# A change to a kernel

A Trainium2 kernel in raw Bass. Each change is traced through the code before it is run; then its result is given, and at the end why.

## The inputs

From the reference program:

~~~python
kernel_name = 'mk_adaln_attn_ffn_d1_seqx_r8_8ddb86'
~~~

The reference program's inputs, by name, type and shape:

~~~text
x: float32 [4, 256, 256]
fside_BxSxS_0: float32 [4, 256, 256]
cond_512: float32 [4, 64]
L0_cond_w: float32 [256]
L0_cond_u: float32 [256]
L0_attn_W_in: float32 [256, 256]
L0_attn_b_in: float32 [256]
L0_attn_W_gate: float32 [256, 256]
L0_attn_b_gate: float32 [256]
L0_attn_forget_lambda: float32 [256]
L0_cond2_w: float32 [256]
L0_cond2_u: float32 [256]
L0_ffn_w_router: float32 [8, 256]
L0_ffn_wg: float32 [8, 640, 256]
L0_ffn_wu: float32 [8, 640, 256]
L0_ffn_wd: float32 [8, 256, 640]
L0_ffn_sg: float32 [2, 640, 256]
L0_ffn_su: float32 [2, 640, 256]
L0_ffn_sd: float32 [2, 256, 640]
~~~

## The kernel

This version passes the check below. Parts that the changes do not touch are left out, as marked.

~~~python
from contextlib import ExitStack
import numpy as np
import concourse.bass as bass
from concourse import mybir
ALU = mybir.AluOpType
ACT = mybir.ActivationFunctionType
F32 = mybir.dt.float32
I32 = mybir.dt.int32
U32 = mybir.dt.uint32
AX_X = mybir.AxisListType.X
P = 128
B, T, C = 4, 256, 256
TD = 64
E, NSH, I = 8, 2, 640
CC = C // P
NTOK = B * T
TT = NTOK // P
TB = T // P
IC = I // P
GU = 2 * I
WCOLS = CC * GU + IC * C
DOWN = CC * GU
NTILES = 2 * TT + E - 1
NPAD = NTILES + 1
SEG = T + 1
W1 = CC * SEG + 1
BEFORE_PROJECT = 6
BEFORE_BETA = 8
NPAR = 7 * CC
RES = 4
ROW = C + 4
LIM = 30.0
EXP_LIM = float(np.exp(np.float32(LIM)))
def build(nc, ctx, xT, fT_d, cond, params, winT, wgateT, wrT, wall, slots, out):
    def sem(name):
        return ctx.enter_context(nc.semaphore(name))
    s_const_in = sem("const_in")
    s_f0_in = sem("f0_in")
    s_frest_in = sem("frest_in")
    s_x0_in = sem("x0_in")
    s_xrest_in = sem("xrest_in")
    s_attnw_in = sem("attnw_in")
    s_shared_in = sem("shared_in")
# ... lines 44 to 58 left out
    s_par3 = sem("par3")
    s_cond_s = sem("cond_s")
    s_cond_t = sem("cond_t")
    s_decay_f = sem("decay_f")
    s_sc_ok = sem("sc_ok")
    s_df = sem("df")
# ... lines 65 to 78 left out
    s_eu1 = sem("eu1")
    s_euv0 = sem("euv0")
    s_euv1 = sem("euv1")
    s_d0 = sem("d0")
    s_d1 = sem("d1")
    s_sc0 = sem("sc0")
    s_sc1 = sem("sc1")
    s_fb0 = sem("fb0")
    s_fb1 = sem("fb1")
    s_sum0 = sem("sum0")
    s_sum1 = sem("sum1")
    s_den0 = sem("den0")
    s_den1 = sem("den1")
    s_th0 = sem("th0")
    s_th1 = sem("th1")
    s_z0 = sem("z0")
    s_z1 = sem("z1")
    s_gate_r = sem("gate_r")
    s_gate_i = sem("gate_i")
    s_thr = sem("thr")
    s_thi = sem("thi")
    s_al = sem("al")
    s_sq = sem("sq")
    s_om = sem("om")
    s_beta = sem("beta")
    s_xb0 = sem("xb0")
    s_xb = sem("xb")
    s_h = sem("h")
    s_x1 = sem("x1")
    s_x2t = sem("x2t")
    s_lgt = sem("lgt")
# ... lines 110 to 159 left out
    def sb(name, shape, dt=F32):
        return ctx.enter_context(nc.sbuf_tensor("sb_" + name, shape, dt))
    WE = sb("weights", [P, E + NSH, WCOLS])
    Z1 = sb("z_first", [P, CC, T])
    X1T = sb("x1_t", [P, CC, T])
    X2T = sb("x2_t", [P, CC, T])
    XR = sb("x2_rows", [P, TT, ROW])
    IDENT2 = sb("ident_twice", [P, P])
    BASE = sb("base_rows", [P, TB, C])
    ACTS = sb("shared_act", [P, NSH, IC, T])
    TG = sb("tanh_gate", [P, 2, T])
    TGG = sb("gate_times_tanh", [P, 2, T])
    WIN = sb("w_in", [P, 2, CC, C])
    WR = sb("w_router", [P, CC, E])
    IDENT = sb("ident", [P, P])
    TRI = sb("tri", [P, P])
    ONES = sb("ones", [P, T])
    ZROW = sb("zero_row", [P, ROW])
    COND = sb("cond", [P, B, TD])
    PAR = sb("params", [P, 96])
    XS = sb("slot_rows", [P, 2, ROW])
    XST = sb("slot_x_t", [P, 2, CC, P])
    WT = sb("slot_weight", [P, NPAD])
    WM = sb("slot_weight_tmp", [P, NPAD])
    TK = sb("slot_token", [P, NPAD])
    TI = sb("slot_token_idx", [P, 2], U32)
    LG = sb("neg_logits", [P, TT, E])
    SC = sb("scores", [P, TT, E])
    MX = sb("top8", [P, TT, E])
    IX = sb("top8_idx", [P, TT, E], U32)
    IXF = sb("top2_idx", [P, 2, TT])
    OH = sb("onehot", [P, 2, TT, E])
    SEL = sb("chosen", [P, TT, E])
    TOT = sb("tile_totals", [P, E, TT])
    INC = sb("running_totals", [P, E, TT])
    POS = sb("positions", [P, E, TT])
    CMP = sb("compare", [P, NPAD, E])
    NT = sb("tiles_of_expert", [P, E])
    CT = sb("tiles_up_to", [P, E])
    ST = sb("first_slot", [P, E])
    SLF = sb("slot_f", [P, 2 * TT])
    SLI = sb("slot_idx", [P, 2 * TT], U32)
    EJF = sb("tile_expert", [P, NPAD])
    EJI = sb("tile_expert_i", [P, NPAD], I32)
    WS = sb("weight_sum", [P, TT])
    IOE = sb("iota_e", [P, TT, E])
    IO128 = sb("iota_128", [P, E, E])
    IOJ = sb("iota_tiles", [P, NPAD, E])
    MASK = sb("scan_mask", [P, E, TT])
    col = {}
    at = 0
    for name, n in (("w", 4), ("u", 4), ("bias", 4), ("lam", 2), ("hb", 4), ("ew", 4), ("dec0", 4),
                    ("sc", 2), ("lt", 2), ("ls", 2), ("ls2", 2), ("lp", 2), ("la", 2), ("lq", 2), ("lm", 2),
                    ("ct", 4), ("ctt", 4), ("df", 4), ("os", 4), ("op", 4), ("dec", 16), ("eps", 1), ("one", 1)):
        col[name] = (at, n)
        at += n
    assert at <= 96
    def par(name, i=0, n=None):
        a, k = col[name]
        return PAR[:, a + i:a + i + (k if n is None else n)]
    late = WE[:, RES:E, :].rearrange("p e n -> p (e n)")
    used = [0]
    def carve(region, at, n):
        a = at[0]
        at[0] += n
        return region[:, a:a + n]
    EK = carve(late, used, 2 * W1).rearrange("p (k w) -> p k w", k=2)
    EU = [carve(late, used, 2 * CC * T).rearrange("p (k n) -> p k n", k=2) for _ in range(2)]
    D = [carve(late, used, W1) for _ in range(2)]
    SF = carve(late, used, 2 * W1).rearrange("p (k w) -> p k w", k=2)
    SBK = carve(late, used, 2 * W1).rearrange("p (k w) -> p k w", k=2)
    TH = carve(late, used, CC * T)
    THR = carve(late, used, CC * T)
    THI = carve(late, used, CC * T)
    AL = carve(late, used, W1)
    XB = carve(late, used, W1)
    H = carve(late, used, W1)
    BT = THR
    assert used[0] <= (E - 1 - RES) * WCOLS
    XA = carve(late, used, CC * NTOK).rearrange("p (c n) -> p c n", c=CC)
    FA = carve(late, used, CC * NTOK).rearrange("p (c n) -> p c n", c=CC)
    assert used[0] <= (E - RES) * WCOLS
    used2 = [0]
    dead = WE[:, E, :]
    SG = carve(dead, used2, I)
    GA = carve(dead, used2, I)
    GAT = carve(dead, used2, I)
    YB = carve(dead, used2, 2 * C).rearrange("p (b n) -> p b n", b=2)
    def data(w1):
        return w1[:, 1:W1].rearrange("p (c t) -> p c t", c=CC)[:, :, 0:T]
    def two(a):
        return a.rearrange("p (c t) -> p c t", c=CC)
    PS = ctx.enter_context(nc.psum_tensor("ps", [P, 8, 512], F32))
    flat = PS[:, :, :].rearrange("p b n -> p (b n)")
# ... lines 254 to 257 left out
    LOGC = TB * E
    CUMC, TOTC = 64, 64 + TT * E
    block = ctx.enter_context(nc.Block())
    @block.sync
    def _(sp):
        rows = "(c p) n -> p c n"
        fv, xv = fT_d.rearrange(rows, p=P), xT.rearrange(rows, p=P)
        sp.dma_start(FA[:, :, 0:T], fv[:, :, 0:T]).then_inc(s_f0_in, 16)
        sp.dma_start(XA[:, :, 0:T], xv[:, :, 0:T]).then_inc(s_x0_in, 16)
        sp.dma_start(WIN[:, 0, :, :], winT.rearrange(rows, p=P)).then_inc(s_attnw_in, 16)
        sp.dma_start(WIN[:, 1, :, :], wgateT.rearrange(rows, p=P)).then_inc(s_attnw_in, 16)
        sp.dma_start(WR[:, :, :], wrT.rearrange(rows, p=P)).then_inc(s_attnw_in, 16)
        sp.dma_start(FA[:, :, T:], fv[:, :, T:]).then_inc(s_frest_in, 16)
        sp.dma_start(XA[:, :, T:], xv[:, :, T:]).then_inc(s_xrest_in, 16)
        for j in range(NSH):
            sp.dma_start(WE[:, E + j, :], wall[E + j]).then_inc(s_shared_in, 16)
        sp.wait_ge(s_zrow, 2)
        slot_v = slots.rearrange("(j p) c -> p j c", p=P)
        sp.dma_start(slot_v, ZROW[:, :].unsqueeze(1).to_broadcast([P, NPAD, ROW])).then_inc(s_slots_init, 16)
        sp.dma_start(out[NTOK:NTOK + P, :], ZROW[:, 0:C]).then_inc(s_out_stored, 16)
        for e in range(RES):
            sp.dma_start(WE[:, e, :], wall[e]).then_inc(s_early_in, 16)
        out_v = out[0:NTOK, :].rearrange("(b t p) c -> p b t c", b=B, p=P)
        with sp.Fori(1, B - 1) as n:
            sp.wait_ge(s_base, n)
            sp.dma_start(out_v[:, bass.ds(n - 1, 1), :, :], BASE[:, :, :].unsqueeze(1)).then_inc(s_out_stored, 16)
        sp.wait_ge(s_x1, B)
        sp.dma_start(WE[:, E - 1, :], wall[E - 1]).then_inc(s_late_in, 16)
        sp.wait_ge(s_z1, B)
        for e in range(RES, E - 1):
            sp.dma_start(WE[:, e, :], wall[e]).then_inc(s_late_in, 16)
        sp.wait_ge(s_base, B - 1)
        sp.dma_start(out_v[:, B - 2, :, :], BASE[:, :, :]).then_inc(s_out_stored, 16)
        sp.wait_ge(s_rows_done, 16 * 2 * TT)
        tiles = slots.rearrange("(j p) c -> p j c", p=P)
        xs = (s_xs_a, s_xs_b)
        for t in range(2):
            sp.dma_start(XS[:, t, :], tiles[:, t, :]).then_inc(xs[t], 16)
        sp.wait_ge(s_base, B)
        sp.dma_start(out_v[:, B - 1, :, :], BASE[:, :, :]).then_inc(s_out_stored, 16)
        with sp.Fori(1, NPAD // 2) as h:
            for p in range(2):
                t = sp.snap(2 * h + p)
                sp.wait_ge(s_xt_done, t - 1)
                sp.wait_ge(s_w_done, t - 1)
                sp.dma_start(XS[:, p:p + 1, :], tiles[:, bass.ds(t, 1), :]).then_inc(xs[p], 16)
    @block.gpsimd
    def _(pool):
# ... lines 306 to 309 left out
        g.memset(IDENT2[:, :], 0.0).then_inc(s_consts, 1)
        pool.wait_ge(s_consts, 4)
        g.affine_select(out=IDENT[:, :], in_=IDENT[:, :], compare_op=ALU.not_equal, fill=1.0, base=0,
                        pattern=[[-1, P]], channel_multiplier=1).then_inc(s_ident_ok, 1)
        g.affine_select(out=IDENT2[:, :], in_=IDENT2[:, :], compare_op=ALU.not_equal, fill=2.0, base=0,
                        pattern=[[-1, P]], channel_multiplier=1).then_inc(s_ident_ok, 1)
        g.affine_select(out=TRI[:, :], in_=TRI[:, :], compare_op=ALU.is_ge, fill=0.0, base=0,
                        pattern=[[1, P]], channel_multiplier=-1).then_inc(s_tri0, 1)
        exact = dict(allow_small_or_imprecise_dtypes=True)
        g.iota(ZROW[:, ROW - 1:ROW], [[0, 1]], base=NTOK, channel_multiplier=1, **exact).then_inc(s_zrow, 2)
        g.iota(XR[:, :, ROW - 1], [[P, TT]], base=0, channel_multiplier=1, **exact).then_inc(s_tokc, 1)
# ... lines 321 to 323 left out
        g.memset(MASK[:, :, :], 1.0).then_inc(s_seps, 1)
        pool.wait_ge(s_seps, 1)
        g.memset(MASK[:, :, 0:1], 0.0).then_inc(s_tri1, 1)
        pool.wait_ge(s_par3, 2)
        g.tensor_tensor(par("ls"), par("ls"), par("lt"), ALU.mult).then_inc(s_par3, 1)
        pool.wait_ge(s_par3, 3)
        g.tensor_tensor(par("ls2"), par("ls"), par("ls"), ALU.mult).then_inc(s_par3, 1)
        pool.wait_ge(s_par3, 4)
        g.tensor_scalar(par("lp"), par("ls2"), 1.0 / 17, 1.0 / 15, ALU.mult, ALU.add).then_inc(s_par3, 1)
        step = 5
        for k in (13, 11, 9, 7, 5, 3, 1):
            pool.wait_ge(s_par3, step)
            g.tensor_tensor(par("lp"), par("lp"), par("ls2"), ALU.mult).then_inc(s_par3, 1)
            pool.wait_ge(s_par3, step + 1)
            g.tensor_scalar(par("lp"), par("lp"), 1.0 / k, None, ALU.add).then_inc(s_par3, 1)
            step += 2
        pool.wait_ge(s_par3, step)
        g.tensor_tensor(par("lp"), par("lp"), par("ls"), ALU.mult).then_inc(s_par3, 1)
        pool.wait_ge(s_par3, step + 1)
        g.tensor_scalar(par("lp"), par("lp"), -8.0, None, ALU.mult).then_inc(s_par3, 1)
        g.tensor_scalar(par("lm"), par("lam"), 0.0, -4.0, ALU.max, ALU.mult).then_inc(s_par3, 1)
        pool.wait_ge(s_par3, step + 3)
        g.tensor_tensor(par("sc"), par("lp"), par("lm"), ALU.add).then_inc(s_sc_ok, 1)
        pool.wait_ge(s_sl_done, 1)
        pool.wait_ge(s_xrc, 1)
        pool.wait_ge(s_xr, B)
        pool.wait_ge(s_slots_init, 16)
        for k in range(2):
            for tt in range(TT):
                j = k * TT + tt
                g.indirect_dma_start(slots, bass.IndirectOffsetOnAxis(SLI[:, j:j + 1], axis=0),
                                     XR[:, tt, :], None).then_inc(s_rows_done, 16)
        def accumulate(t, p, first=False):
            pool.wait_ge(s_y_done, t + 1)
            if not first:
                pool.wait_ge(s_acc, 16 * t)
            pool.sem_inc(s_turn, 1)
            pool.wait_ge(s_out_stored, 16 * (B + 1))
            g.indirect_dma_start(out, bass.IndirectOffsetOnAxis(TI[:, p:p + 1], axis=0), YB[:, p, :],
                                 None, compute_op=ALU.add).then_inc(s_acc, 16)
        accumulate(0, 0, first=True)
        with pool.Fori(0, NTILES // 2) as h:
            for k in range(2):
                accumulate(2 * h + (1 + k), (1 + k) % 2)
        pool.wait_ge(s_acc, 16 * NTILES)
    def tokens(tile, n):
        return tile[:, :, n * T:(n + 1) * T] if isinstance(n, int) else tile[:, :, bass.ds(n * T, T)]
    def first(n):
        return isinstance(n, int) and n == 0
    def column(name, n, i=0):
        a, _ = col[name]
        return PAR[:, a + i + n:a + i + n + 1] if isinstance(n, int) else PAR[:, bass.ds(n + (a + i), 1)]
    @block.scalar
    def _(act):
        a = nc.scalar
        act.dma_start(PAR[:, 0:NPAR], params).then_inc(s_const_in, 16)
        act.dma_start(COND[:, :, :], cond.partition_broadcast(P)).then_inc(s_const_in, 16)
        def keys(n, n1):
            act.wait_ge(s_kmin, n1)
            a.activation(data(EK[:, 0, :]), data(EK[:, 1, :]), ACT.Exp).then_inc(s_ek, 1)
        def decays(n, n1, L):
            for cc in range(CC):
                last = a.activation(D[L][:, 1 + cc * SEG:1 + cc * SEG + T], ONES[:, :], ACT.Copy,
                                    scale=column("dec", n, (L * CC + cc) * B))
            last.then_inc((s_d0, s_d1)[L], 1)
        def exp_uk(n, n1, L):
            for cc in range(CC):
                last = a.activation(EU[L][:, 0, cc * T:(cc + 1) * T], tokens(FA, n)[:, cc, :], ACT.Exp,
                                    bias=par("u", L * CC + cc, 1))
            last.then_inc((s_eu0, s_eu1)[L], 1)
        def next_keys(n, n1):
            n2 = n + 2 if isinstance(n, int) else act.snap(n + 2)
            keys(n1, n2)
            decays(n1, n2, 0)
            exp_uk(n1, n2, 0)
        def tanh_x(n, n1):
            if first(n):
                act.wait_ge(s_x0_in, 16)
            else:
                act.wait_ge(s_xrest_in, 16)
            a.activation(two(TH), tokens(XA, n), ACT.Tanh, scale=0.5).then_inc(s_th0, 1)
        def invert(n, n1, L):
            act.wait_ge((s_den0, s_den1)[L], n1)
            if L == 1:
                act.wait_ge(s_xb0, n1)
            a.activation(Z1[:, :, :], two(EU[L][:, 0, :]), ACT.Ln).then_inc((s_ln0, s_ln1)[L], 1)
            act.wait_ge((s_ln0, s_ln1)[L], n)
            a.activation(Z1[:, :, :], Z1[:, :, :], ACT.Exp, scale=-1.0).then_inc((s_rc0, s_rc1)[L], 1)
        def gates(n, n1):
            act.wait_ge(s_gate_r, n1)
# ... lines 414 to 423 left out
            for cc in range(CC):
                last = a.activation(THI[:, cc * T:(cc + 1) * T], psI[:, cc * T:(cc + 1) * T], ACT.Tanh,
                                    scale=0.5, bias=par("hb", cc, 1))
            last.then_inc(s_thi, 1)
            act.wait_ge(s_al, n1)
            a.activation(two(BT), data(AL), ACT.Square).then_inc(s_sq, 1)
            act.wait_ge(s_sq, n1)
            a.activation(BT, BT, ACT.Identity, scale=-1.0, bias=par("one")).then_inc(s_om, 1)
        def beta(n, n1):
            act.wait_ge(s_om, n1)
            a.activation(BT, BT, ACT.Sqrt, bias=par("eps")).then_inc(s_beta, 1)
        def tanh_x1(n, n1):
            act.wait_ge(s_x1, n1)
            a.activation(two(TH), X1T[:, :, :], ACT.Tanh, scale=0.5).then_inc(s_th1, 1)
        def rows(n, n1):
            act.wait_ge(s_x2t, n1)
            dst = XR[:, 2 * n:2 * n + 2, 0:C] if isinstance(n, int) else XR[:, bass.ds(2 * n, 2), 0:C]
            a.copy(dst, psR.rearrange("p (t c) -> p t c", t=TB)).then_inc(s_xr, 1)
        def base_rows(m, m1):
            act.wait_ge(s_down_done, m1)
            act.wait_ge(s_out_stored, 16 * m1)
            a.activation(BASE[:, :, :].rearrange("p t c -> p (t c)"), psB, ACT.Copy,
                         scale=0.5).then_inc(s_base, 1)
        def tanh_gate(m, c):
            act.wait_ge(s_gu_done, m * (NSH * IC) + (c + 1))
            if c >= 2:
                act.wait_ge(s_act_done, m * (NSH * IC) + (c - 1))
            a.activation(TG[:, c % 2, :], PS[:, c % 4, 0:T], ACT.Tanh, scale=0.5).then_inc(s_tg_done, 1)
        act.wait_ge(s_const_in, 32)
        a.activation(par("ew"), par("w"), ACT.Exp).then_inc(s_par0, 1)
        act.wait_ge(s_par0, 1)
        a.activation(par("dec0"), par("ew"), ACT.Exp, scale=-1.0).then_inc(s_par1, 1)
        keys(0, 1)
        act.wait_ge(s_cond_s, 1)
        a.activation(par("ctt"), par("ct"), ACT.Tanh, scale=0.5).then_inc(s_cond_t, 1)
        act.wait_ge(s_thr_lam, 1)
        a.activation(par("lt"), par("la"), ACT.Exp, scale=-1.0).then_inc(s_par2, 1)
        act.wait_ge(s_decay_f, 1)
        act.wait_ge(s_ones_ok, 1)
        decays(0, 1, 0)
        exp_uk(0, 1, 0)
        decays(0, 1, 1)
        exp_uk(0, 1, 1)
        tanh_x(0, 1)
        act.wait_ge(s_sc_ok, 1)
        gates(0, 1)
        beta(0, 1)
        tanh_x1(0, 1)
        next_keys(0, 1)
        def batch(n, n1, m, last):
            rows(m, n)
# ... lines 475 to 489 left out
            if last:
                act.wait_ge(s_lg, B)
                a.activation(SC[:, :, :], LG[:, :, :], ACT.Exp).then_inc(s_r_e, 1)
            else:
                next_keys(n, n1)
            base_rows(m, n)
        with act.Fori(1, B - 1) as n:
            n1 = act.snap(n + 1)
            batch(n, n1, act.snap(n - 1), False)
        batch(B - 1, B, B - 2, True)
        rows(B - 1, B)
        for c in range(NSH * IC):
            tanh_gate(B - 1, c)
        def slot_x(t, p):
            act.wait_ge(s_xt_done, t + 1)
            act.wait_ge(s_at_done, t - 1)
            act.wait_ge(s_up_done, t - 1)
            a.copy(XST[:, p, :, :].rearrange("p c n -> p (c n)"), psX).then_inc(s_xst_done, 1)
        def silu(t, p, first):
            act.wait_ge(s_gate_done, t + 1)
            if not first:
                act.wait_ge(s_ga_done, t)
            a.activation(SG, psGU[p][:, 0:I], ACT.Silu).then_inc(s_sg_done, 1)
        def act_t(t):
            act.wait_ge(s_at_done, t + 1)
            a.copy(GAT, psA).then_inc(s_att_done, 1)
# ... lines 516 to 518 left out
        base_rows(B - 1, B)
        silu(0, 0, True)
        with act.Fori(0, NTILES // 2) as h:
            for k in range(2):
# ... lines 523 to 525 left out
                slot_x(t + 1, 1 - p)
                silu(t, p, False)
        act_t(NTILES - 1)
    @block.vector
    def _(dve):
        v = nc.vector
        for row in (EK[:, 0, :], EK[:, 1, :], D[0], D[1], AL, XB):
            v.memset(row[:, 0:W1:SEG], 0.0)
        v.memset(par("eps"), 1e-6)
        v.memset(par("one"), 1.0)
        v.memset(ONES[:, :], 1.0).then_inc(s_ones_ok, 1)
        def key_min(n, n1):
            dve.wait_ge(s_f0_in if first(n) else s_frest_in, 16)
            v.tensor_scalar(data(EK[:, 1, :]), tokens(FA, n), LIM, None, ALU.min).then_inc(s_kmin, 1)
        key_min(0, 1)
        dve.wait_ge(s_const_in, 32)
        v.scalar_tensor_tensor(par("la"), par("lam"), -1.0, par("lam"), ALU.mult, ALU.max).then_inc(s_thr_lam, 1)
        v.tensor_reduce(par("ct"), COND[:, :, :], AX_X, ALU.add).then_inc(s_cond_s, 1)
        v.tensor_scalar(par("hb"), par("bias"), 0.5, None, ALU.mult)
        dve.wait_ge(s_cond_t, 1)
        v.tensor_scalar(par("df"), par("ctt"), 0.25, 0.75, ALU.mult, ALU.add).then_inc(s_df, 1)
        v.tensor_scalar(par("os"), par("ctt"), -0.05, -0.45, ALU.mult, ALU.add)
        v.tensor_scalar(par("op"), par("ctt"), 0.05, 0.45, ALU.mult, ALU.add)
        dve.wait_ge(s_df, 1)
        dve.wait_ge(s_par1, 1)
        for lc in range(2 * CC):
            last = v.tensor_scalar(par("dec", lc * B, B), par("df"), par("dec0", lc, 1), None, ALU.mult)
        last.then_inc(s_decay_f, 1)
        dve.wait_ge(s_par2, 1)
        v.tensor_scalar(par("lq"), par("lt"), 2.0, None, ALU.add).then_inc(s_par3, 1)
        dve.wait_ge(s_par3, 1)
        v.reciprocal(par("ls"), par("lq")).then_inc(s_par3, 1)
        def keys(n, n1):
            dve.wait_ge(s_ek, n1)
            v.tensor_tensor(data(EK[:, 1, :]), data(EK[:, 0, :]), tokens(FA, n), ALU.mult).then_inc(s_ekv, 1)
        def euk_v(n, n1, L):
            dve.wait_ge((s_eu0, s_eu1)[L], n1)
            v.scalar_tensor_tensor(two(EU[L][:, 1, :]), two(EU[L][:, 0, :]), EXP_LIM, tokens(FA, n), ALU.min,
                                   ALU.mult).then_inc((s_euv0, s_euv1)[L], 1)
        def scans(n, n1, L, back):
            if not back:
                dve.wait_ge((s_d0, s_d1)[L], n1)
                dve.wait_ge(s_ekv, n1)
            for k in range(2):
                if back:
                    last = v.tensor_tensor_scan(SBK[:, k, ::-1], D[L][:, ::-1], EK[:, k, ::-1], 0.0,
                                                ALU.mult, ALU.add)
                else:
                    last = v.tensor_tensor_scan(SF[:, k, :], D[L], EK[:, k, :], 0.0, ALU.mult, ALU.add)
            if back:
                last.then_inc((s_sc0, s_sc1)[L], 1)
        def sums(n, n1, L):
            dve.wait_ge((s_sc0, s_sc1)[L], n1)
            for cc in range(CC):
                a0 = 1 + cc * SEG
                last = v.scalar_tensor_tensor(SF[:, :, a0:a0 + T], SBK[:, :, a0 + 1:a0 + 1 + T], D[L][:, a0:a0 + 1],
                                              SF[:, :, a0:a0 + T], ALU.mult, ALU.add)
            last.then_inc((s_fb0, s_fb1)[L], 1)
            dve.wait_ge((s_fb0, s_fb1)[L], n1)
            dve.wait_ge((s_euv0, s_euv1)[L], n1)
            v.scalar_tensor_tensor(two(EU[L][:, 0, :]), two(EU[L][:, 0, :]), EXP_LIM, data(SF[:, 0, :]), ALU.min,
                                   ALU.add).then_inc((s_sum0, s_sum1)[L], 1)
            v.tensor_tensor(two(EU[L][:, 1, :]), data(SF[:, 1, :]), two(EU[L][:, 1, :]),
                            ALU.add).then_inc((s_sum0, s_sum1)[L], 1)
            dve.wait_ge((s_sum0, s_sum1)[L], 2 * n + 1)
            v.tensor_scalar(EU[L][:, 0, :], EU[L][:, 0, :], 1e-8, None, ALU.max).then_inc((s_den0, s_den1)[L], 1)
        def gated(n, n1, L, dst, between=()):
            dve.wait_ge((s_rc0, s_rc1)[L], n1)
            dve.wait_ge((s_den0, s_den1)[L], n1)
            v.tensor_tensor(two(EU[L][:, 0, :]), two(EU[L][:, 0, :]), Z1[:, :, :],
                            ALU.mult).then_inc((s_t0, s_t1)[L], 1)
            dve.wait_ge((s_sum0, s_sum1)[L], 2 * n1)
            v.scalar_tensor_tensor(two(EU[L][:, 1, :]), two(EU[L][:, 1, :]), column("os", n), Z1[:, :, :],
                                   ALU.mult, ALU.mult).then_inc((s_nr0, s_nr1)[L], 1)
            for step in between[0:1]:
                step()
            dve.wait_ge((s_t0, s_t1)[L], n)
            dve.wait_ge((s_nr0, s_nr1)[L], n1)
            v.scalar_tensor_tensor(EU[L][:, 1, :], EU[L][:, 0, :], -2.0, EU[L][:, 1, :], ALU.add,
                                   ALU.mult).then_inc((s_zp0, s_zp1)[L], 1)
            for step in between[1:2]:
                step()
            for step in between[2:3]:
                step()
            dve.wait_ge((s_th0, s_th1)[L], n1)
            dve.wait_ge((s_zp0, s_zp1)[L], n)
            if L == 1:
                dve.wait_ge(s_gu_done, n * (NSH * IC))
            v.scalar_tensor_tensor(dst[:, :, :], two(TH), 1.0, two(EU[L][:, 1, :]), ALU.add,
                                   ALU.mult).then_inc((s_z0, s_z1)[L], 1)
        def attention(n, n1):
            dve.wait_ge(s_thi, n1)
            v.scalar_tensor_tensor(data(XB), two(THI), 1.0, Z1[:, :, :], ALU.add, ALU.mult).then_inc(s_xb0, 1)
            dve.wait_ge(s_xb0, n1)
            dve.wait_ge(s_beta, n1)
            v.scalar_tensor_tensor(data(XB), data(XB), 0.5, two(BT), ALU.mult, ALU.mult).then_inc(s_xb, 1)
            dve.wait_ge(s_xb, n1)
            v.tensor_tensor_scan(H, AL, XB, 0.0, ALU.mult, ALU.add).then_inc(s_h, 1)
            dve.wait_ge(s_h, n1)
            dve.wait_ge(s_x0_in if first(n) else s_xrest_in, 16)
            v.tensor_tensor(X1T[:, :, :], tokens(XA, n), data(H), ALU.add).then_inc(s_x1, 1)
        def neg_logits(n, n1):
            dve.wait_ge(s_lgt, n1)
            dst = LG[:, 2 * n:2 * n + 2, :] if isinstance(n, int) else LG[:, bass.ds(2 * n, 2), :]
            v.tensor_scalar(dst, psL[:, 0:LOGC].rearrange("p (t e) -> p t e", t=TB), -1.0, 88.0, ALU.mult,
                            ALU.min).then_inc(s_lg, 1)
        def shared_mul(m, c):
            dve.wait_ge(s_tg_done, m * (NSH * IC) + (c + 1))
            v.scalar_tensor_tensor(TGG[:, c % 2, :], TG[:, c % 2, :], 1.0, PS[:, c % 4, 0:T], ALU.add,
                                   ALU.mult).then_inc(s_tgg_done, 1)
        def shared_out(m, c):
            j, ic = divmod(c, IC)
            dve.wait_ge(s_tgg_done, m * (NSH * IC) + (c + 1))
            v.tensor_tensor(ACTS[:, j, ic, :], TGG[:, c % 2, :], PS[:, c % 4, T:2 * T],
                            ALU.mult).then_inc(s_act_done, 1)
        def shared_act(m, c):
            shared_mul(m, c)
            shared_out(m, c)
        def divided(L, dst):
            dve.wait_ge((s_den0, s_den1)[L], 1)
            v.reciprocal(dst[:, :, :], two(EU[L][:, 0, :])).then_inc((s_rc0, s_rc1)[L], 1)
            dve.wait_ge((s_rc0, s_rc1)[L], 1)
            dve.wait_ge((s_sum0, s_sum1)[L], 2)
            v.scalar_tensor_tensor(two(EU[L][:, 1, :]), two(EU[L][:, 1, :]), column("op", 0), dst[:, :, :],
                                   ALU.mult, ALU.mult).then_inc((s_nr0, s_nr1)[L], 1)
        def sigmoid_times(L, dst):
            dve.wait_ge((s_th0, s_th1)[L], 1)
            dve.wait_ge((s_nr0, s_nr1)[L], 1)
            v.scalar_tensor_tensor(dst[:, :, :], two(TH), 1.0, two(EU[L][:, 1, :]), ALU.add,
                                   ALU.mult).then_inc((s_z0, s_z1)[L], 1)
        def first_front():
            keys(0, 1)
            scans(0, 1, 0, False)
            scans(0, 1, 0, True)
            euk_v(0, 1, 0)
            sums(0, 1, 0)
            divided(0, Z1)
            sigmoid_times(0, Z1)
            scans(0, 1, 1, False)
            scans(0, 1, 1, True)
            euk_v(0, 1, 1)
            sums(0, 1, 1)
            divided(1, X2T)
            attention(0, 1)
            sigmoid_times(1, X2T)
        def front(n, n1, m):
            keys(n, n1)
            scans(n, n1, 0, False)
            scans(n, n1, 0, True)
            neg_logits(m, n)
            euk_v(n, n1, 0)
            sums(n, n1, 0)
            shared_act(m, 0)
            euk_v(n, n1, 1)
            gated(n, n1, 0, Z1, (lambda: shared_mul(m, 1), lambda: shared_out(m, 1)))
            scans(n, n1, 1, False)
            shared_act(m, 2)
            shared_act(m, 3)
            scans(n, n1, 1, True)
            shared_act(m, 4)
            shared_act(m, 5)
            sums(n, n1, 1)
            shared_act(m, 6)
            attention(n, n1)
            shared_act(m, 7)
            gated(n, n1, 1, X2T, (lambda: shared_mul(m, 8), lambda: shared_out(m, 8),
                                  lambda: shared_mul(m, 9)))
            shared_out(m, 9)
# ... lines 694 to 701 left out
        M = B - 1
        fl = "p t e -> p (t e)"
        dve.wait_ge(s_r_e, 1)
        v.tensor_scalar(SC[:, :, :], SC[:, :, :], 1.0, None, ALU.add).then_inc(s_r_e1, 1)
        dve.wait_ge(s_r_e1, 1)
        v.reciprocal(SC[:, :, :].rearrange(fl), SC[:, :, :].rearrange(fl)).then_inc(s_r_s, 1)
# ... lines 708 to 747 left out
        dve.wait_ge(s_r_cmp, 1)
        v.tensor_reduce(NT[:, :], CMP[:, 0:E, :], AX_X, ALU.add).then_inc(s_r_red, 1)
        dve.wait_ge(s_r_red, 1)
        v.tensor_tensor_scan(CT[:, :], ONES[:, 0:E], NT[:, :], 0.0, ALU.mult, ALU.add).then_inc(s_r_ct, 1)
# ... lines 752 to 763 left out
        dve.wait_ge(s_r_oh, 2)
        v.tensor_reduce(SLF[:, :], OH[:, :, :, :].rearrange("p k t e -> p (k t) e"), AX_X, ALU.add).then_inc(s_r_slot, 1)
        dve.wait_ge(s_r_slot, 2)
        v.tensor_copy(SLI[:, :], SLF[:, :]).then_inc(s_sl_done, 1)
        v.tensor_tensor(CMP[:, :, :], IOJ[:, :, :], CT[:, :].unsqueeze(1).to_broadcast([P, NPAD, E]),
                        ALU.is_ge).then_inc(s_r_ej, 1)
        dve.wait_ge(s_r_ej, 1)
        v.tensor_reduce(EJF[:, :], CMP[:, :, :], AX_X, ALU.add).then_inc(s_r_ejr, 1)
        dve.wait_ge(s_r_ejr, 1)
        v.tensor_scalar(EJF[:, :], EJF[:, :], float(E - 1), None, ALU.min).then_inc(s_r_ejm, 1)
        dve.wait_ge(s_r_ejm, 1)
        v.tensor_copy(EJI[:, :], EJF[:, :]).then_inc(s_ej_done, 1)
# ... lines 776 to 778 left out
        def weights(t, p, loads):
            dve.wait_ge(xs[p], loads)
            c1 = (slice(t, t + 1) if isinstance(t, int) else bass.ds(t, 1))
            v.tensor_scalar(WM[:, c1], XS[:, p, C:C + 1], EJF[:, c1], XS[:, p, C + 2:C + 3], ALU.is_equal,
                            ALU.mult).then_inc(s_w0_done, 1)
            v.tensor_copy(TK[:, c1], XS[:, p, C + 3:C + 4])
            dve.wait_ge(s_w0_done, t + 1)
            v.tensor_tensor(WT[:, c1], WM[:, c1], XS[:, p, C + 1:C + 2], ALU.add).then_inc(s_w_done, 1)
        def gate_up(t, p, first):
            dve.wait_ge(s_sg_done, t + 1)
            dve.wait_ge(s_up_done, t + 1)
            if not first:
                dve.wait_ge(s_at_done, t)
            v.tensor_tensor(GA, SG, psGU[p][:, I:2 * I], ALU.mult).then_inc(s_ga_done, 1)
        def weighted(t, p, wait_acc):
            dve.wait_ge(s_dn_done, t + 1)
            if wait_acc:
                dve.wait_ge(s_acc, 16 * (t - 1))
            c1 = (slice(t, t + 1) if isinstance(t, int) else bass.ds(t, 1))
            v.tensor_scalar(YB[:, p, :], psGU[p][:, GU:GU + C], WT[:, c1], None, ALU.mult)
            v.tensor_copy(TI[:, p:p + 1], TK[:, c1]).then_inc(s_y_done, 1)
        weights(0, 0, 16)
        gate_up(0, 0, True)
        for t in (1, 2):
            weights(t, t % 2, 16 * (t // 2 + 1))
# ... lines 804 to 814 left out
    def _(pe):
        mm = nc.tensor.matmul
        def project(n, n1):
            pe.wait_ge(s_z0, n1)
            if first(n):
                pe.wait_ge(s_attnw_in, 48)
            else:
                pe.wait_ge(s_xr, n)
            for g, ps, done in ((1, psR, s_gate_r), (0, psI, s_gate_i)):
                for ec in range(CC):
                    for dc in range(CC):
                        last = mm(ps[:, ec * T:(ec + 1) * T], WIN[:, g, dc, ec * P:(ec + 1) * P], Z1[:, dc, :],
                                  start=(dc == 0), stop=(dc == CC - 1))
                last.then_inc(done, 1)
        def to_rows(n, n1):
            pe.wait_ge(s_z1, n1)
            pe.wait_ge(s_thi, n1)
            for tt in range(TB):
                for cc in range(CC):
# ... lines 834 to 843 left out
        def x1_rows(n):
            if not first(n):
                pe.wait_ge(s_base, n)
            for tt in range(TB):
                for cc in range(CC):
                    mm(psB[:, tt * C + cc * P:tt * C + (cc + 1) * P], X1T[:, cc, tt * P:(tt + 1) * P],
                       IDENT2[:, :], start=(tt + cc == 0), stop=False)
        def shared_gate_up(m, chunks):
            for c in chunks:
                j, ic = divmod(c, IC)
                if c >= 4:
                    pe.wait_ge(s_act_done, m * (NSH * IC) + (c - 3))
                for g in range(2):
                    for hc in range(CC):
                        a0 = hc * GU + g * I + ic * P
                        last = mm(PS[:, c % 4, g * T:(g + 1) * T], WE[:, E + j, a0:a0 + P], X2T[:, hc, :],
                                  start=(hc == 0), stop=(hc == CC - 1))
                last.then_inc(s_gu_done, 1)
        def shared_down(m, experts, tiles=range(TB)):
            for j in experts:
                for tt in tiles:
                    for ic in range(IC):
                        if tt == 0:
                            pe.wait_ge(s_act_done, m * (NSH * IC) + (j * IC + ic + 1))
                        a0 = DOWN + ic * C
                        last = mm(psB[:, tt * C:(tt + 1) * C], ACTS[:, j, ic, tt * P:(tt + 1) * P],
                                  WE[:, E + j, a0:a0 + C], start=False,
                                  stop=(j + tt + ic == NSH + TB + IC - 3))
            if j + tt == NSH + TB - 2:
                last.then_inc(s_down_done, 1)
# ... lines 874 to 878 left out
        def batch(n, n1, m):
            shared_gate_up(m, range(BEFORE_PROJECT))
            project(n, n1)
            shared_gate_up(m, range(BEFORE_PROJECT, NSH * IC))
# ... lines 883 to 898 left out
        sel = SEL[:, :, :].rearrange("p t e -> p e t")
        mm(psL[:, CUMC:CUMC + TT * E], TRI[:, :], sel, start=True, stop=True)
        mm(psL[:, TOTC:TOTC + TT * E], ONES[:, 0:P], sel, start=True, stop=True).then_inc(s_r_cnt, 1)
        x1_rows(B - 1)
        shared_gate_up(B - 1, range(1, NSH * IC))
# ... lines 904 to 914 left out
        def expert(t):
            c1 = (slice(t, t + 1) if isinstance(t, int) else bass.ds(t, 1))
            return pe.value_load(EJI[0:1, c1], min_val=0, max_val=E - 1)
        def slot_x(t, p, loads):
            pe.wait_ge(xs[p], loads)
            pe.wait_ge(s_xst_done, t)
            for cc in range(CC):
                last = nc.tensor.transpose(psX[:, cc * P:(cc + 1) * P], XS[:, p, cc * P:(cc + 1) * P], IDENT[:, :])
            last.then_inc(s_xt_done, 1)
# ... lines 924 to 936 left out
        def act_t(t):
            pe.wait_ge(s_ga_done, t + 1)
            for ic in range(IC):
                last = nc.tensor.transpose(psA[:, ic * P:(ic + 1) * P], GA[:, ic * P:(ic + 1) * P], IDENT[:, :])
            last.then_inc(s_at_done, 1)
        def down(t, p):
            e = expert(t)
            pe.wait_ge(s_att_done, t + 1)
            for ic in range(IC):
                last = mm(psGU[p][:, GU:GU + C], GAT[:, ic * P:(ic + 1) * P],
                          wflat[:, bass.ds(e * WCOLS + (DOWN + ic * C), C)], start=(ic == 0), stop=(ic == IC - 1))
            last.then_inc(s_dn_done, 1)
        pe.wait_ge(s_act_done, B * NSH * IC)
        gate_up(0, 0, False)
        pe.wait_ge(s_base, B)
        pe.wait_ge(s_xst_done, 2)
# ... lines 953 to 957 left out
        with pe.Fori(1, NTILES // 2) as h:
            for k in range(2):
# ... lines 960 to 962 left out
                act_t(t - 1)
                gate_up(t, p, True)
                down(t - 1, 1 - p)
        act_t(NTILES - 1)
        down(NTILES - 1, (NTILES - 1) % 2)
def kernel(x, fside_BxSxS_0, cond_512, L0_cond_w, L0_cond_u, L0_attn_W_in, L0_attn_b_in, L0_attn_W_gate,
           L0_attn_b_gate, L0_attn_forget_lambda, L0_cond2_w, L0_cond2_u, L0_ffn_w_router, L0_ffn_wg,
           L0_ffn_wu, L0_ffn_wd, L0_ffn_sg, L0_ffn_su, L0_ffn_sd):
    import concourse.bacc as bacc
    from concourse.bass_utils import run_bass_kernel_spmd
    def arr(a):
        return np.ascontiguousarray(np.asarray(a))
    def columns(*vectors):
        return arr(np.concatenate([arr(v).reshape(CC, P).T for v in vectors], axis=1))
    def weights(g, u, d):
        g, u, d = arr(g), arr(u), arr(d)
        n = g.shape[0]
        gu = np.concatenate([g.transpose(0, 2, 1), u.transpose(0, 2, 1)], axis=2)
        gu = gu.reshape(n, CC, P, GU).transpose(0, 2, 1, 3).reshape(n, P, CC * GU)
        dn = d.transpose(0, 2, 1).reshape(n, IC, P, C).transpose(0, 2, 1, 3).reshape(n, P, IC * C)
        return np.concatenate([gu, dn], axis=2)
    arrays = {
        "xT": arr(arr(x).reshape(NTOK, C).T),
        "fT": arr(arr(fside_BxSxS_0).reshape(NTOK, C).T),
        "cond": arr(cond_512),
        "params": columns(L0_cond_w, L0_cond2_w, L0_cond_u, L0_cond2_u, L0_attn_b_in, L0_attn_b_gate,
                          L0_attn_forget_lambda),
        "winT": arr(arr(L0_attn_W_in).T),
        "wgateT": arr(arr(L0_attn_W_gate).T),
        "wrT": arr(arr(L0_ffn_w_router).T),
        "wall": arr(np.concatenate([weights(L0_ffn_wg, L0_ffn_wu, L0_ffn_wd),
                                    weights(L0_ffn_sg, L0_ffn_su, L0_ffn_sd)], axis=0)),
    }
    nc = bacc.Bacc("TRN2", target_bir_lowering=False, num_devices=1)
    args = {k: nc.dram_tensor(k, a.shape, mybir.dt.from_np(a.dtype), kind="ExternalInput").ap()
            for k, a in arrays.items()}
    slots = nc.dram_tensor("slots", [NPAD * P, ROW], F32, kind="Internal").ap()
    out = nc.dram_tensor("out", [NTOK + P, C], F32, kind="ExternalOutput").ap()
    with ExitStack() as ctx:
        build(nc, ctx, args["xT"], args["fT"], args["cond"], args["params"], args["winT"], args["wgateT"],
              args["wrT"], args["wall"], slots, out)
    r = run_bass_kernel_spmd(nc, [arrays], core_ids=[0])
    return r.results[0]["out"][0:NTOK].reshape(B, T, C)
~~~

## The check

Each version is built for the chip and then run in the instruction-level simulator with its race detector on. The run must end, and the outputs must be finite and agree with the reference within bounds. A version can fail by a data race, a semaphore race, a deadlock, NaN or inf, wrong values, a read of memory that it has not written, or a refusal by the build. The simulator fills memory that was never written with NaN and refuses most reads of bytes that still belong to an earlier tile.

## Change 1, to the kernel above

~~~diff
--- before.py
+++ after.py
@@ -31,7 +31,7 @@
 ROW = C + 4
 LIM = 30.0
 EXP_LIM = float(np.exp(np.float32(LIM)))
-def build(nc, ctx, xT, fT_d, cond, params, winT, wgateT, wrT, wall, slots, out):
+def build(nc, ctx, xT, fT_d, params, winT, wgateT, wrT, wall, slots, out):
     def sem(name):
         return ctx.enter_context(nc.semaphore(name))
     s_const_in = sem("const_in")
@@ -97,6 +97,7 @@
     s_gate_i = sem("gate_i")
     s_thr = sem("thr")
     s_thi = sem("thi")
+    s_thi1 = sem("thi1")
     s_al = sem("al")
     s_sq = sem("sq")
     s_om = sem("om")
@@ -175,8 +176,8 @@
     TRI = sb("tri", [P, P])
     ONES = sb("ones", [P, T])
     ZROW = sb("zero_row", [P, ROW])
-    COND = sb("cond", [P, B, TD])
-    PAR = sb("params", [P, 96])
+    PARIN = sb("params_in", [P, NPAR + B * TD])
+    PAR = sb("params", [P, 84])
     XS = sb("slot_rows", [P, 2, ROW])
     XST = sb("slot_x_t", [P, 2, CC, P])
     WT = sb("slot_weight", [P, NPAD])
@@ -213,10 +214,15 @@
                     ("ct", 4), ("ctt", 4), ("df", 4), ("os", 4), ("op", 4), ("dec", 16), ("eps", 1), ("one", 1)):
         col[name] = (at, n)
         at += n
-    assert at <= 96
+        if name == "lam":
+            assert at == NPAR
+            at = 0
+            COL_IN = dict(col)
+    assert at <= 84
+    COND = PARIN[:, NPAR:].rearrange("p (b t) -> p b t", b=B)
     def par(name, i=0, n=None):
         a, k = col[name]
-        return PAR[:, a + i:a + i + (k if n is None else n)]
+        return (PARIN if name in COL_IN else PAR)[:, a + i:a + i + (k if n is None else n)]
     late = WE[:, RES:E, :].rearrange("p e n -> p (e n)")
     used = [0]
     def carve(region, at, n):
@@ -344,6 +350,16 @@
         g.tensor_scalar(par("lm"), par("lam"), 0.0, -4.0, ALU.max, ALU.mult).then_inc(s_par3, 1)
         pool.wait_ge(s_par3, step + 3)
         g.tensor_tensor(par("sc"), par("lp"), par("lm"), ALU.add).then_inc(s_sc_ok, 1)
+        for L in range(2):
+            pool.wait_ge((s_fb0, s_fb1)[L], 1)
+            pool.wait_ge((s_euv0, s_euv1)[L], 1)
+            g.tensor_tensor(two(EU[L][:, 1, :]), data(SF[:, 1, :]), two(EU[L][:, 1, :]),
+                            ALU.add).then_inc((s_sum0, s_sum1)[L], 1)
+        pool.wait_ge(s_thi, 1)
+        pool.wait_ge(s_z0, 1)
+        g.tensor_scalar(THI, THI, 1.0, None, ALU.add).then_inc(s_thi1, 1)
+        pool.wait_ge(s_thi1, 1)
+        g.tensor_tensor(data(XB), two(THI), Z1[:, :, :], ALU.mult).then_inc(s_xb0, 1)
         pool.wait_ge(s_sl_done, 1)
         pool.wait_ge(s_xrc, 1)
         pool.wait_ge(s_xr, B)
@@ -376,8 +392,7 @@
     @block.scalar
     def _(act):
         a = nc.scalar
-        act.dma_start(PAR[:, 0:NPAR], params).then_inc(s_const_in, 16)
-        act.dma_start(COND[:, :, :], cond.partition_broadcast(P)).then_inc(s_const_in, 16)
+        act.dma_start(PARIN[:, :], params).then_inc(s_const_in, 16)
         def keys(n, n1):
             act.wait_ge(s_kmin, n1)
             a.activation(data(EK[:, 0, :]), data(EK[:, 1, :]), ACT.Exp).then_inc(s_ek, 1)
@@ -449,19 +464,20 @@
             if c >= 2:
                 act.wait_ge(s_act_done, m * (NSH * IC) + (c - 1))
             a.activation(TG[:, c % 2, :], PS[:, c % 4, 0:T], ACT.Tanh, scale=0.5).then_inc(s_tg_done, 1)
-        act.wait_ge(s_const_in, 32)
+        act.wait_ge(s_const_in, 16)
         a.activation(par("ew"), par("w"), ACT.Exp).then_inc(s_par0, 1)
         act.wait_ge(s_par0, 1)
         a.activation(par("dec0"), par("ew"), ACT.Exp, scale=-1.0).then_inc(s_par1, 1)
-        keys(0, 1)
         act.wait_ge(s_cond_s, 1)
         a.activation(par("ctt"), par("ct"), ACT.Tanh, scale=0.5).then_inc(s_cond_t, 1)
+        keys(0, 1)
         act.wait_ge(s_thr_lam, 1)
         a.activation(par("lt"), par("la"), ACT.Exp, scale=-1.0).then_inc(s_par2, 1)
         act.wait_ge(s_decay_f, 1)
         act.wait_ge(s_ones_ok, 1)
         decays(0, 1, 0)
         exp_uk(0, 1, 0)
+        act.wait_ge(s_decay_f, 2)
         decays(0, 1, 1)
         exp_uk(0, 1, 1)
         tanh_x(0, 1)
@@ -538,19 +554,20 @@
             dve.wait_ge(s_f0_in if first(n) else s_frest_in, 16)
             v.tensor_scalar(data(EK[:, 1, :]), tokens(FA, n), LIM, None, ALU.min).then_inc(s_kmin, 1)
         key_min(0, 1)
-        dve.wait_ge(s_const_in, 32)
+        dve.wait_ge(s_const_in, 16)
+        v.tensor_reduce(par("ct"), COND[:, :, :], AX_X, ALU.add).then_inc(s_cond_s, 1)
         v.scalar_tensor_tensor(par("la"), par("lam"), -1.0, par("lam"), ALU.mult, ALU.max).then_inc(s_thr_lam, 1)
-        v.tensor_reduce(par("ct"), COND[:, :, :], AX_X, ALU.add).then_inc(s_cond_s, 1)
         v.tensor_scalar(par("hb"), par("bias"), 0.5, None, ALU.mult)
         dve.wait_ge(s_cond_t, 1)
         v.tensor_scalar(par("df"), par("ctt"), 0.25, 0.75, ALU.mult, ALU.add).then_inc(s_df, 1)
-        v.tensor_scalar(par("os"), par("ctt"), -0.05, -0.45, ALU.mult, ALU.add)
-        v.tensor_scalar(par("op"), par("ctt"), 0.05, 0.45, ALU.mult, ALU.add)
         dve.wait_ge(s_df, 1)
         dve.wait_ge(s_par1, 1)
         for lc in range(2 * CC):
             last = v.tensor_scalar(par("dec", lc * B, B), par("df"), par("dec0", lc, 1), None, ALU.mult)
-        last.then_inc(s_decay_f, 1)
+            if lc % CC == CC - 1:
+                last.then_inc(s_decay_f, 1)
+        v.tensor_scalar(par("os"), par("ctt"), -0.05, -0.45, ALU.mult, ALU.add)
+        v.tensor_scalar(par("op"), par("ctt"), 0.05, 0.45, ALU.mult, ALU.add)
         dve.wait_ge(s_par2, 1)
         v.tensor_scalar(par("lq"), par("lt"), 2.0, None, ALU.add).then_inc(s_par3, 1)
         dve.wait_ge(s_par3, 1)
@@ -574,7 +591,7 @@
                     last = v.tensor_tensor_scan(SF[:, k, :], D[L], EK[:, k, :], 0.0, ALU.mult, ALU.add)
             if back:
                 last.then_inc((s_sc0, s_sc1)[L], 1)
-        def sums(n, n1, L):
+        def sums(n, n1, L, both=True):
             dve.wait_ge((s_sc0, s_sc1)[L], n1)
             for cc in range(CC):
                 a0 = 1 + cc * SEG
@@ -585,8 +602,9 @@
             dve.wait_ge((s_euv0, s_euv1)[L], n1)
             v.scalar_tensor_tensor(two(EU[L][:, 0, :]), two(EU[L][:, 0, :]), EXP_LIM, data(SF[:, 0, :]), ALU.min,
                                    ALU.add).then_inc((s_sum0, s_sum1)[L], 1)
-            v.tensor_tensor(two(EU[L][:, 1, :]), data(SF[:, 1, :]), two(EU[L][:, 1, :]),
-                            ALU.add).then_inc((s_sum0, s_sum1)[L], 1)
+            if both:
+                v.tensor_tensor(two(EU[L][:, 1, :]), data(SF[:, 1, :]), two(EU[L][:, 1, :]),
+                                ALU.add).then_inc((s_sum0, s_sum1)[L], 1)
             dve.wait_ge((s_sum0, s_sum1)[L], 2 * n + 1)
             v.tensor_scalar(EU[L][:, 0, :], EU[L][:, 0, :], 1e-8, None, ALU.max).then_inc((s_den0, s_den1)[L], 1)
         def gated(n, n1, L, dst, between=()):
@@ -616,6 +634,8 @@
         def attention(n, n1):
             dve.wait_ge(s_thi, n1)
             v.scalar_tensor_tensor(data(XB), two(THI), 1.0, Z1[:, :, :], ALU.add, ALU.mult).then_inc(s_xb0, 1)
+            recurrence(n, n1)
+        def recurrence(n, n1):
             dve.wait_ge(s_xb0, n1)
             dve.wait_ge(s_beta, n1)
             v.scalar_tensor_tensor(data(XB), data(XB), 0.5, two(BT), ALU.mult, ALU.mult).then_inc(s_xb, 1)
@@ -658,15 +678,16 @@
             scans(0, 1, 0, False)
             scans(0, 1, 0, True)
             euk_v(0, 1, 0)
-            sums(0, 1, 0)
+            sums(0, 1, 0, both=False)
             divided(0, Z1)
             sigmoid_times(0, Z1)
+            dve.wait_ge(s_sum0, 2)
             scans(0, 1, 1, False)
             scans(0, 1, 1, True)
             euk_v(0, 1, 1)
-            sums(0, 1, 1)
+            sums(0, 1, 1, both=False)
             divided(1, X2T)
-            attention(0, 1)
+            recurrence(0, 1)
             sigmoid_times(1, X2T)
         def front(n, n1, m):
             keys(n, n1)
@@ -984,9 +1005,10 @@
     arrays = {
         "xT": arr(arr(x).reshape(NTOK, C).T),
         "fT": arr(arr(fside_BxSxS_0).reshape(NTOK, C).T),
-        "cond": arr(cond_512),
-        "params": columns(L0_cond_w, L0_cond2_w, L0_cond_u, L0_cond2_u, L0_attn_b_in, L0_attn_b_gate,
-                          L0_attn_forget_lambda),
+        "params": arr(np.concatenate([
+            columns(L0_cond_w, L0_cond2_w, L0_cond_u, L0_cond2_u, L0_attn_b_in, L0_attn_b_gate,
+                    L0_attn_forget_lambda),
+            np.broadcast_to(arr(cond_512).reshape(1, B * TD), (P, B * TD))], axis=1)),
         "winT": arr(arr(L0_attn_W_in).T),
         "wgateT": arr(arr(L0_attn_W_gate).T),
         "wrT": arr(arr(L0_ffn_w_router).T),
@@ -999,7 +1021,7 @@
     slots = nc.dram_tensor("slots", [NPAD * P, ROW], F32, kind="Internal").ap()
     out = nc.dram_tensor("out", [NTOK + P, C], F32, kind="ExternalOutput").ap()
     with ExitStack() as ctx:
-        build(nc, ctx, args["xT"], args["fT"], args["cond"], args["params"], args["winT"], args["wgateT"],
+        build(nc, ctx, args["xT"], args["fT"], args["params"], args["winT"], args["wgateT"],
               args["wrT"], args["wall"], slots, out)
     r = run_bass_kernel_spmd(nc, [arrays], core_ids=[0])
     return r.results[0]["out"][0:NTOK].reshape(B, T, C)
~~~

### Trace

1. The diff, in its order.
 - `build` loses `cond`.
 - A new semaphore, `s_thi1`.
 - `PARIN` [128, 14+256] replaces the `COND` tile and the first 14 columns of `PAR`. `PAR` shrinks to 84 columns.
 - The column table restarts at 0 after `lam`. `COND` becomes a view of `PARIN`, and `par` picks the tile by name.
 - Pool gains four kinds of operation: the second sum for each L (`EU[L][:,1]`, `SF[:,1]`, `s_sum0`/`s_sum1`), `THI + 1` (`s_thi1`), and the product into `XB` (`s_xb0`).
 - ACT issues one parameter DMA, waits for 16, moves `keys(0, 1)` later and adds a wait `s_decay_f` 2.
 - DVE waits for 16, swaps `la` and `ct`, increments `s_decay_f` twice, and moves `os`/`op` after `dec`.
 - `sums` gets `both`, `attention` is split into `recurrence`, and `first_front` uses them with a new `s_sum0` 2 wait.
 - The host joins cond onto params.

2. Columns. w 4, u 4, bias 4, lam 2 gives 14, and NPAR = 7*2 = 14, so the assert holds. After the reset: hb 4, ew 4, dec0 4 make 12; sc, lt, ls, ls2, lp, la, lq, lm at 2 each make 28; ct, ctt, df, os, op make 48; dec makes 64; eps and one make 66. This is below 84. `column` always reads `PAR`. Its printed uses are `dec`, `os` and `op`, all of which live in `PAR`. `u`, `w`, `bias` and `lam` go through `par`, which picks `PARIN`. The host array is [128, 14+256], the same as `PARIN`, and the view `(b t)` with b=4 gives t=64. Every byte of `PARIN` is written by the single DMA before the waits for 16.

3. The ACT and DVE start. Can the moved `keys(0, 1)` form a cycle? ACT now waits for `s_cond_s` first. DVE raises it after `key_min` and the DMA, with no need for `s_ek`. DVE then waits for `s_cond_t` and `s_par1`, both raised by ACT without `s_ek`. DVE's first `s_ek` wait comes in `first_front`. ACT's `s_thr_lam` wait is met by `la`, which precedes DVE's wait on `s_cond_t`. No cycle forms.

4. `s_decay_f`. With CC=2 the increments come at lc=1 and lc=3. `decays(0, 1, 0)` reads dec columns 0..7 (lc 0 and 1), covered by value 1. `decays(0, 1, 1)` reads lc 2 and 3 and waits for 2. Both increments come from DVE in order, so value 1 means lc=1. This split is sound.

5. `os`/`op` moved. They carry no increment. The following `lq` instruction increments `s_par3` and DVE waits `s_par3` 1, and VectorE is strict FIFO, so both are finished before `divided` reads `op` as a scalar. `hb` is read by ACT in `gates` after further DVE increments such as `s_decay_f` 2. That closes too.

6. Pool's second sum, L=0. It reads `SF[:,1]` (after `s_fb0` 1, which follows both cc updates) and `EU[0][:,1]` (after `s_euv0` 1). All operands are fp32 in SBUF, legal for GpSimd. Is `SF` overwritten while Pool reads it? `scans(0, 1, 1, False)` writes `SF`, and it is preceded by the new `dve.wait_ge(s_sum0, 2)`. For L=1 the next write of `SF` is in `front(1)`, after `divided(1, X2T)` has waited `s_sum1` 2. The buffers are guarded.

7. The count on `s_sum0`. In `sums(0, 1, 0, both=False)` DVE issues `EU[0][:,0] = min(..) + SF[:,0]` with `.then_inc(s_sum0, 1)`. Then comes `dve.wait_ge(s_sum0, 2 * n + 1)`, that is 1, and then the `tensor_scalar` that reads and rewrites `EU[0][:,0]` with max 1e-8. Before the change both increments came from DVE in order: the first sum gave 1, the second gave 2. Value 1 could only mean the first sum. Now who can supply value 1?
 DVE: it waits `s_fb0` 1 and `s_euv0` 1, then issues the first sum.
 Pool: `pool.wait_ge(s_fb0, 1)`, `pool.wait_ge(s_euv0, 1)`, then its own sum with an increment of the same semaphore.
 Both start from the same two conditions, and nothing orders one completion against the other. The semaphore goes 0, 1, 2, and the 1 may come from either engine.

8. Does anything else hold the DVE max until the first sum lands? Between the two DVE instructions there is only this wait. If Pool's increment meets it, the max may read `EU[0][:,0]` with the first sum's last elements not yet written. The Trainium skill says that the DRAIN does not make a same-engine read-after-write safe without a semaphore, so FIFO issue does not save it. Pool might usually be slower (about 2x on two-input work), but that is timing and no ordering. Can Pool be held elsewhere? Its earlier waits are on `s_par3` and finish in the start phase; they do not depend on DVE's first sum.

9. L=1 repeats it: `s_sum1` 1 is waited for by DVE, while Pool increments `s_sum1` after `s_fb1` and `s_euv1`. The wait for 2 in `divided` is unambiguous, as it needs both. From n=1 on, `sums` runs with `both=True`, the value already stands at 2, and Pool is no longer involved, so 3 is DVE's own.

10. Deadlock with Pool in order. Pool's L=1 sum needs `s_fb1`, which needs the `s_sum0` 2 wait, met by Pool's earlier L=0 sum. Then `s_thi` 1 comes from ACT's `gates`, needing `s_z0` through PE and `s_sc_ok`, raised earlier on Pool. The `s_z0` path needs no L=1 sum. `gates` is partly left out; the printed parts show no need for Pool's later work. `recurrence` waits for `s_xb0` 1 from Pool. No cycle is visible.

11. THI and XB. Pool rewrites `THI` in place after `s_thi` 1 and reads it after `s_thi1` 1. Z1 is complete by `s_z0` 1. The `XB` data columns are 1..256 and 258..513, while DVE's memset touches 0, 257 and 514, so they are disjoint. `s_xb0` 1 comes only from Pool: DVE's first increment to it is in `attention(1)`, after `recurrence(0)` waited for 1. Z1's next writer, `invert` for n=1, waits `s_den0` 2, which DVE raises after that wait. These close.

12. Weighing. Layout, DMA, decay split and buffer reuse hold. The fault is the shared count: `wait_ge(s_sum0, 1)` can be met by a DVE or a Pool increment with nothing ordering them, on every build of the program. Its consequence would be an unordered read of `EU[0][:,0]`, but the ambiguous wait itself is what is met first. The simulated values may well be right on the usual timing. The forecast is a semaphore race on `s_sum0` in the first batch, with a data race report as the alternative.

Verdict before the run: it fails with a semaphore race (chance of passing: 5 in 100).

### Result

The version failed with a semaphore race.

~~~text
SemaphoreRace: DVE (I-704) waits for semaphore $151 sum0 >= 1, which can be met by Pool (I-188) (incremented it to 1) and also by DVE (I-702) (incremented it to 2): on hardware the wait may pass after either.
~~~

## Trying a fix

Step 7 found this: DVE's I-704 is the wait for `sum0` at 1, Pool's I-188 the moved sum and DVE's I-702 its own first sum. Pool's increment must follow DVE's; one wait inside Pool's loop supplies that, for step 9's `s_sum1` too, leaving all counts unchanged.

~~~diff
--- before.py
+++ after.py
@@ -354,4 +354,5 @@
             pool.wait_ge((s_fb0, s_fb1)[L], 1)
             pool.wait_ge((s_euv0, s_euv1)[L], 1)
+            pool.wait_ge((s_sum0, s_sum1)[L], 1)
             g.tensor_tensor(two(EU[L][:, 1, :]), data(SF[:, 1, :]), two(EU[L][:, 1, :]),
                             ALU.add).then_inc((s_sum0, s_sum1)[L], 1)
~~~

Value 1 can now come only from DVE's first sum, and Pool's increment to 2 is ordered after the increment that DVE's wait counts. The new wait closes no cycle: DVE's first sum for each L needs no Pool sum of that L, and L=0 precedes L=1 on Pool. Later batches keep their counts. The remaining risk is a hidden fault around the moved `THI` and `XB` work, whose printed waits appear to close. Chance of passing: 88 in 100.

The patched version passed the check.

The run confirms that nothing else in the check stopped the version; it was not run on a chip. The L=1 half was not tested alone. "Pool's increment must follow DVE's" holds only while both share a semaphore and DVE's wait counts to 1: the two sums write different halves of `EU[L]`, so the patch cures the fault with more order than the data need. Pool's second sum can no longer overlap DVE's first; the move to Pool stays.

## Why change 1 failed

The message applies the rule: a wait that unordered increments can each meet is a race. In the passing kernel DVE made both increments in order, so 1 meant the denominator sum. A chip is exposed too: if Pool's increment releases the wait, the `1e-8` max may read `EU[L][:, 0, :]` while DVE's sum is still landing. How many elements would be stale was not measured.

The trace in hindsight. The forecast was right, and step 7 decided it by asking who can supply value 1. Step 1 says "Pool gains four kinds of operation", but it lists three, and the diff adds three. Nothing later rests on that count. Step 4 says that `decays(0, 1, 0)` reads `dec` columns 0..7; with n = 0, `column("dec", n, (L * CC + cc) * B)` picks only columns 0 and 4 of `dec`, which value 1 covers all the same. Step 8 says of Pool "Its earlier waits are on `s_par3`"; Pool also waits for `s_consts` 4 and `s_seps` 1 before that loop, which leaves the finding intact. In this run's message Pool's increment comes first, so step 8 was right to give the likely timing no weight as an order. Step 9's same pattern on `s_sum1` is not named by the message, but follows from the same lines, and the patched version orders it too. Step 10 rested partly on left-out lines of `gates`; the patched version keeps the same Pool order with one more wait and ended, so no deadlock arose there in the simulator.

To carry over. When one of two operations that each increment the same semaphore by 1 moves to another engine, recheck every intermediate wait on it: unless the two increments are ordered, a value below the total no longer says which of the two has finished.
